# A change to a kernel

A Trainium2 kernel in raw Bass. Each change is traced through the code before it is run; then its result is given, and at the end why.

## The inputs

From the reference program:

~~~python
kernel_name = 'mk_flamingo_gated_d2_seqx_r8_1ddd31'
~~~

The reference program's inputs, by name, type and shape:

~~~text
x: float32 [8, 256, 256]
ctx_2048: float32 [8, 64, 256]
mask_1xSxS2_ff0: float32 [1, 256, 64]
g_xattn: float32 [2]
g_ffn: float32 [2]
L0_xattn_Wq: float32 [256, 2048]
L0_xattn_bq: float32 [2048]
L0_xattn_Wk: float32 [256, 512]
L0_xattn_bk: float32 [512]
L0_xattn_Wv: float32 [256, 512]
L0_xattn_bv: float32 [512]
L0_xattn_Wo: float32 [2048, 256]
L0_xattn_qn_w: float32 [128]
L0_xattn_kn_w: float32 [128]
L0_ffn_wq: float32 [256, 2048]
L0_ffn_bq: float32 [2048]
L0_ffn_wk: float32 [256, 2048]
L0_ffn_bk: float32 [2048]
L0_ffn_wv: float32 [256, 2048]
L0_ffn_bv: float32 [2048]
L0_ffn_wo: float32 [2048, 256]
L0_ffn_bo: float32 [256]
L0_ffn_ln1_w: float32 [256]
L0_ffn_ln1_b: float32 [256]
L0_ffn_ln2_w: float32 [256]
L0_ffn_ln2_b: float32 [256]
L0_ffn_w_gate: float32 [256, 4]
L0_ffn_we1: float32 [4, 256, 256]
L0_ffn_be1: float32 [4, 256]
L0_ffn_we2: float32 [4, 256, 256]
L0_ffn_be2: float32 [4, 256]
L1_xattn_wq: float32 [256, 2048]
L1_xattn_wk: float32 [256, 512]
L1_xattn_wv: float32 [256, 512]
L1_xattn_wo: float32 [2048, 256]
L1_xattn_wk_ctx: float32 [256, 512]
L1_xattn_wv_ctx: float32 [256, 512]
L1_xattn_q_norm_w: float32 [128]
L1_xattn_k_norm_w: float32 [128]
L1_ffn_gate_w: float32 [704, 256]
L1_ffn_up_w: float32 [704, 256]
L1_ffn_down_w: float32 [256, 704]
L1_ffn_gate_s: float32 [704]
L1_ffn_up_s: float32 [704]
L1_ffn_down_s: float32 [256]
~~~

## The kernel

This version passes the check below. Parts that the changes do not touch are left out, as marked.

~~~python
from collections import namedtuple
from contextlib import ExitStack
import numpy as np
import concourse.bass as bass
from concourse import mybir
F32 = mybir.dt.float32
F32R = mybir.dt.float32r
ALU = mybir.AluOpType
ACT = mybir.ActivationFunctionType
AX = mybir.AxisListType
P = 128
B, S, D = 8, 256, 256
SC = 64
T = S // P
KD = D // P
HD = 128
NH, NKV = 16, 4
G = 4
HG = NH // G
GW = HG * HD
E = 4
NI = G * B
# ... lines 23 to 29 left out
H2 = HD // 2
# ... lines 31 to 34 left out
def pos(n):
    return max(n, 0) if isinstance(n, int) else n
# ... lines 37 to 43 left out
def build(nc, d, out, spill, stop=99):
    ctx = ExitStack()
    with ctx:
        def lasting_sem(name):
            return ctx.enter_context(nc.semaphore(name))
# ... lines 49 to 56 left out
        def sb(name, shape, dt=F32, where=ctx):
            return where.enter_context(nc.sbuf_tensor(name, shape, dt))
        pA = psum("pA", [P, 2, 512])
# ... lines 60 to 74 left out
        bar = lasting_sem("bar")
# ... lines 76 to 90 left out
        def stream_sp(sp, raw_in, split_done, src, cw, step, s, first=0):
            sp.wait_ge(split_done, pos(step - 1))
            sp.dma_start(RAW[:, s, 0:cw], src[ds(step - first)].rearrange("a p c -> p a c")
                         ).then_inc(raw_in[s], 16)
        def split(pool, raw_in, split_hi, split_done, cw, step, s, slot):
# ... lines 96 to 98 left out
            hi = Wh[slot][:, ds(col, cw)]
            pool.tensor_copy(hi, raw).then_inc(split_hi, 1)
            pool.wait_ge(split_hi, step + 1)
            pool.tensor_tensor(Wl[slot][:, ds(col, cw)], raw, hi.bitcast(F32),
                               ALU.subtract).then_inc(split_done, 1)
        c_half, c_tanh, out_done = (lasting_sem(x) for x in ("c_half", "c_tanh", "out_done"))
# ... lines 105 to 107 left out
        nmr = sb("nmr", [P, B, T])
        bst1 = sb("bst1", [P, 2, T, 6])
        lgs = sb("lgs", [P, B * T, E])
        wg = sb("wg", [P, KD, E])
# ... lines 112 to 118 stand in the diff
        def row_norm(name, scope, xn=None, first=0, keep=0):
            s_bs, s_st, s_p, s_rs, s_xn = (sem(f"{name}_{x}") for x in ("bst", "stats", "pool", "rstd", "xn"))
            bst = sb(name + "_bst", [P, 2, T, 6], F32, scope)
            if xn is None:
# ... lines 123 to 130 left out
            def inverse(e, b):
                e.wait_ge(s_st, b - first + 1)
                e.tensor_scalar(rstd[:, 0, b, :], mv[:, 0, b, :, 1], 1e-5, 1.0, ALU.add, ALU.mult).then_inc(s_p, 1)
# ... lines 134 to 151 left out
        n1 = {x: lasting_sem("n1_" + x) for x in
              ("ld", "bst", "stats", "pool", "coef", "spill", "xn", "tr", "xa", "hi", "lo", "r1")}
        def first_stats(e, b):
            for t in range(T):
                e.bn_stats(bst1[:, b % 2, t, :], R[:, T * b + t, :]).then_inc(n1["bst"], 1)
            e.wait_ge(n1["bst"], T * b + T)
            for t in range(T):
                ins = e.bn_aggr(mv[:, 0, b, t, :], bst1[:, b % 2, t, :])
            ins.then_inc(n1["stats"], 1)
        def first_coefficients(e, b):
# ... lines 162 to 164 left out
            def step(ins, last=False):
                nonlocal done
                done += 1
                ins.then_inc(n1["pool"], 1)
                e.wait_ge(n1["pool"], done)
            e.wait_ge(n1["stats"], b + 1)
# ... lines 171 to 178 left out
            e.tensor_scalar(x, x, -1.0, None, ALU.mult).then_inc(n1["coef"], 1)
        def first_rows(e, b, xn):
            e.wait_ge(n1["coef"], b + 1)
# ... lines 182 to 184 left out
            ins.then_inc(n1["xn"], 1)
        def first_turn(e, b, xn, bank):
            e.wait_ge(n1["xn"], b + 1)
# ... lines 188 to 196 left out
        def first_high(e, b, xa):
            e.activation(XTh[:, :, columns(b)], xa, ACT.Copy).then_inc(n1["hi"], 1)
        def first_low(e, b, xa):
            e.wait_ge(n1["hi"], b + 1)
            e.tensor_tensor(XTl[:, :, columns(b)], xa, XTh[:, :, columns(b)].bitcast(F32), ALU.subtract
                            ).then_inc(n1["lo"], 1)
# ... lines 203 to 227 left out
        def folded_high(e, q, step, s, slot):
# ... lines 229 to 233 left out
            e.activation(Wh[slot][:, ds(c * CW_X0, CW_X0)], RAW[:, s, 0:CW_X0], ACT.Copy).then_inc(q["hi"], 1)
# ... lines 235 to 245 left out
        def first_stage(name, q, norm, xn, cT, wkv, kb, ss, KTh, KTl, VT, Ah, Al, bk, bv, wcol, mask):
# ... lines 247 to 251 left out
            def sp(e):
# ... lines 253 to 263 left out
                e.dma_start(bv[:, :], d["x0_bv"]).then_inc(q["cb"], 16)
# ... lines 265 to 274 left out
                for j, n in enumerate(("ln1_w", "ln1_b", "ln2_w", "ln2_b")):
                    e.dma_start(lnp[:, j, :], d["f0_" + n]).then_inc(n1["ld"], 16)
# ... lines 277 to 281 left out
            def pe(e):
# ... lines 283 to 300 left out
                def weights_of(h):
                    e.wait_ge(q["split"], h + 1)
# ... lines 303 to 305 left out
                def norm_tr(b):
                    e.wait_ge(q["one"], 1)
                    e.wait_ge(q["nlo"], pos(b - 1))
                    norm.turn(e, b, bank(b)).then_inc(q["tr"], 1)
# ... lines 310 to 388 left out
            def dve(e):
# ... lines 390 to 399 left out
                def low(b):
                    e.wait_ge(q["nhi"], b + 1)
                    e.tensor_tensor(XTl[:, :, columns(b)], halves_of(bank(b)), XTh[:, :, columns(b)].bitcast(F32),
                                    ALU.subtract).then_inc(q["nlo"], 1)
                def keys_low(c):
                    e.wait_ge(q["te"], c + 1)
# ... lines 406 to 438 left out
            def pool(e):
                def inverse(c):
                    e.wait_ge(q["sq"], c + 1)
                    e.tensor_scalar(ss[:, c, :], ss[:, c, :], 1.0 / HD, 1e-6, ALU.mult, ALU.add).then_inc(q["p"], 1)
# ... lines 443 to 476 left out
        def self_constants(e):
            c, done = f0_tiles, f0_q["const"]
            e.dma_start(c.cosd[:, :], d["cosd"]).then_inc(done, 16)
            e.dma_start(c.sind[:, :], d["sind"]).then_inc(done, 16)
            e.dma_start(c.mask[:, :], d["mask_f0"]).then_inc(done, 16)
            e.dma_start(c.bo[:, :], d["f0_bo"].partition_broadcast(P)).then_inc(done, 16)
            e.dma_start(c.bqk[:, :, :].rearrange("p a n -> p (a n)"), d["f0_bqk"]).then_inc(done, 16)
            e.dma_start(wg[:, :, :].rearrange("p k e -> p (k e)"), d["w_gate"]).then_inc(done, 16)
            e.dma_start(c.bv[:, 0, :], d["f0_bv"][0:GW].partition_broadcast(P)).then_inc(f0_q["bias0"], 16)
        def self_proj_qk(e, i, n):
            o, b, g = pA[:, n % 2, :], slice((i % B) * S, (i % B + 1) * S), i // 8
            for a in range(2):
                h = 2 * (n // 2) + a
                for k in range(KD):
                    at = KD * GW * (n % 2) + k * GW + h * HD
                    w = slice(at, at + HD)
                    xh, xl = XTh[:, k, b], XTl[:, k, b]
                    e.matmul(o[:, a * S:(a + 1) * S], Wh[g % 2][:, w], xh, start=(k == 0), stop=False)
                    e.matmul(o[:, a * S:(a + 1) * S], Wh[g % 2][:, w], xl, start=False, stop=False)
                    ins = e.matmul(o[:, a * S:(a + 1) * S], Wl[g % 2][:, w], xh, start=False, stop=(k == KD - 1))
            ins.then_inc(f0_q["proj"], 1)
# ... lines 498 to 514 left out
        def cross_attention_0():
# ... lines 516 to 519 left out
            VT = sb("x0_VT", [P, NKV, B * SC], F32, x0)
            bv = sb("x0_bv", [P, NKV], F32, x0)
# ... lines 522 to 551 left out
            xa = [VT[:, 2, :].rearrange("p (k n) -> p k n", k=KD), sb("x0_xa", [P, KD, S], F32, x0)[:, :, :]]
# ... lines 553 to 558 left out
            UNITS = (2 * G - 1) * HG
            def half_and_head(u):
                return u // HG + 1, u % HG
            def sp(e):
# ... lines 563 to 573 left out
                def spill_rows(b):
                    e.wait_ge(q["acc"], 25 + b)
                    e.dma_start(spill[:, T * b:T * b + T, :], R[:, T * b:T * b + T, :]).then_inc(n1["spill"], 16)
# ... lines 577 to 580 left out
            def pool(e):
                def vs(i):
                    j = i // 2
                    e.wait_ge(q["vw"], 2 * j)
                    src = VT[:, ds(i // B), ds((i % B) * SC, P)]
                    e.tensor_copy(VSh[:, :], src).then_inc(q["vhi"], 1)
                    e.wait_ge(q["vhi"], j + 1)
                    e.tensor_tensor(VSl[:, :], src, VSh[:, :].bitcast(F32), ALU.subtract).then_inc(q["vs"], 1)
                def norms(i, s):
                    e.wait_ge(q["sq"], T * i + T)
                    e.wait_ge(q["s1"], pos(i - 1))
                    e.tensor_scalar(rq[:, s], ssq[:, :, :], HD * 1e-6, None, ALU.add).then_inc(q["rqa"], 1)
# ... lines 593 to 595 left out
                def body(i, s, nxt):
                    first, last = i == 0, i == NI - 1
# ... lines 598 to 602 left out
                    if nxt:
                        low_w(e, q["hi"], q["split"], CW_F0, i, s, 0)
                    else:
                        low_w(e, q["hi"], q["split"], CW_X0, i, s, (i // 8 + 1) % 2)
                    if i + 1 < 24 and (i + 1) % 8 < len(BASE):
                        folded(e, q, i + 1, 1 - s)
                    if s == 1 and not last:
                        vs(i + 1)
                    if not (i >= NI - 2):
# ... lines 612 to 619 stand in the diff
            def pe(e):
                def proj(i, s, t):
                    e.wait_ge(q["split"], pos(i - 2))
                    slot = (i // 8) % 2
                    e.wait_ge(q["sq"], pos(T * (i - 1) + t + 1))
                    for k in range(KD):
# ... lines 626 to 630 left out
                        ins = three(e, pA[:, t, :].rearrange("p (c n) -> p c n", c=HG), x_part(XTh, i, k, t),
                                    x_part(XTl, i, k, t), wh, wl, k == 0, k == KD - 1)
                    ins.then_inc(q["proj"], 1)
                def vw(i, hp):
                    e.wait_ge(q["vs"], i // 2 + 1)
                    e.wait_ge(q["split"], i)
                    slot = (i // 8) % 2
                    e.wait_ge(q["vwe"], i + hp)
                    if i == 30 and hp == 0:
                        e.wait_ge(n1["xa"], 2)
# ... lines 641 to 643 left out
                def unit(u):
                    j, h = half_and_head(u)
                    e.wait_ge(q["split"], pos(8 * (j // 2 - 1) + h + 1) if j > 1 else 0)
                    e.wait_ge(q["al"], pos(u - 1))
                    key_weights(e, j, h, KTh, KTl, pT[:, u % 2, :]).then_inc(q["ap"], 1)
                def scores(i):
# ... lines 650 to 656 left out
                    ins.then_inc(q["sc"], 1)
# ... lines 658 to 667 left out
                def out_proj(i, s):
                    e.wait_ge(q["pte"], i + 1)
                    e.wait_ge(q["vwe"], pos((i - s if not isinstance(i, int) else 2 * (i // 2)) + 2))
                    e.wait_ge(q["acc"], i)
# ... lines 672 to 676 left out
                def turn(i, b):
                    e.wait_ge(q["vwe"], i + 1)
                    e.wait_ge(n1["xa"], b)
                    first_turn(e, b, xn[:, b % 2], pO).then_inc(n1["tr"], 1)
                def body(i, s, nxt):
                    first, last = i == 0, i == NI - 1
                    if first:
                        for t in range(T):
                            proj(0, 0, t)
                        for t in range(T):
                            proj(1, 1, t)
# ... lines 688 to 693 stand in the diff
                        vw(i, 0)
                    if two_more:
                        proj(i + 2, s, 0)
                    if i + 1 < UNITS:
                        unit(i + 1)
                    if s == 0:
                        vw(i, 1)
                    if two_more:
                        proj(i + 2, s, 1)
                    if not last:
# ... lines 704 to 711 stand in the diff
                    if not first and not last:
                        out_proj(i - 1, 1 - s)
                def next_proj(n):
                    e.wait_ge(q["sq"], T * NI)
                    e.wait_ge(q["split"], NI - 4)
                    e.wait_ge(n1["lo"], 1)
# ... lines 718 to 723 stand in the diff
                    j, h = half_and_head(u)
                    e.wait_ge(q["ap"], u + 1)
                    e.wait_ge(q["sc"], pos(HB * (j - 1)) if j > 1 else 0)
                    e.activation(of_head(Ah[j % 2], h), by_batch(pT[:, u % 2, :]), ACT.Copy).then_inc(q["ah"], 1)
                def squares(i, s, t):
                    e.wait_ge(q["proj"], T * i + t + 1)
                    e.wait_ge(q["rqa"], i)
                    for h in range(HG):
                        x = pA[:, t, h * HD:(h + 1) * HD]
# ... lines 733 to 737 left out
                def vw_ev(i, hp):
                    e.wait_ge(q["vw"], i + hp + 1)
                    e.wait_ge(q["f"], pos(i - 2))
                    for r in range(2):
                        for par in range(2):
                            ins = e.activation(VW[par * SC:(par + 1) * SC, i // 2 % 2, r, hp, :],
                                               pO[r * SC:(r + 1) * SC, par * D:(par + 1) * D], ACT.Copy)
                    ins.then_inc(q["vwe"], 1)
                def body(i, s, nxt):
                    first, last = i == 0, i == NI - 1
# ... lines 748 to 752 left out
                    if s == 0:
                        vw_ev(i, 0)
                    e.wait_ge(q["proj"], T * i)
                    if nxt:
# ... lines 757 to 762 stand in the diff
                    if not (i >= NI - 2):
                        squares(i + 2, s, 0)
                    if i in (29, 31):
                        take_turn(i - 29)
# ... lines 767 to 770 left out
                    e.activation(PT[:, s, :, :], pS[:, 1, :].rearrange("p (a n) -> p a n", a=2), ACT.Copy
# ... lines 772 to 776 left out
                def take_turn(b):
                    e.wait_ge(n1["tr"], b + 1)
                    e.wait_ge(n1["lo"], pos(b - 1))
                    if b == 0:
                        e.wait_ge(n1["ld"], 64)
                    first_affine(e, xa[b % 2], pO).then_inc(n1["xa"], 1)
# ... lines 783 to 788 stand in the diff
                    j, h = half_and_head(u)
                    e.wait_ge(q["ah"], u + 1)
                    e.tensor_tensor(of_head(Al[j % 2], h), by_batch(pT[:, u % 2, :]),
                                    of_head(Ah[j % 2], h).bitcast(F32), ALU.subtract).then_inc(q["al"], 1)
                def softmax(i, s):
                    e.wait_ge(q["sc"], i + 1)
# ... lines 795 to 801 left out
                    for t in range(T):
                        ins = e.tensor_tensor(PB[:, t], PB[:, t], bc(mask[:, t, :], 1, HG), ALU.add)
# ... lines 804 to 809 left out
                    if i >= 2:
                        add_out(i - 2)
                    if i + 1 < UNITS:
                        unit_low(i + 1)
                    e.wait_ge(q["ex"], i + 1)
                    e.tensor_reduce(sm[:, :, :], PB[:, :, :, :], AX.X, ALU.add).then_inc(q["sm"], 1)
# ... lines 816 to 820 left out
                def add_out(i):
                    e.wait_ge(q["f"], i + 1)
                    e.wait_ge(q["acc"], i)
                    r = R[:, ds(T * (i % 8), T), :]
                    e.scalar_tensor_tensor(r, pF[:, :].rearrange("p (t n) -> p t n", t=T), tanhg[:, 0:1], r,
                                           ALU.mult, ALU.add).then_inc(q["acc"], 1)
                def body(i, s, nxt):
                    first, last = i == 0, i == NI - 1
# ... lines 829 to 834 stand in the diff
                    if 27 <= i < 31:
                        b = i - 27
                        if b >= 2:
# ... lines 838 to 847 stand in the diff
            return opening, Phase(sp, pool, act, dve, pe)
        opening, cross0 = cross_attention_0()
        x0.close()
        def self_attention(name, scope, w_here, cw_here, w_next, cw_next):
            NQ, NT = 6, 4
            SW, OFF, WID, MASK = 3 * P, (0, P), (P, S), (slice(P, S), slice(0, S))
# ... lines 854 to 864 stand in the diff
            rs = sb(name + "_rs", [P, HG, T], F32, scope)
            PT = sb(name + "_PT", [P, 2, SW], F32, scope)
            OTh = sb(name + "_OTh", [P, 2, HG, S], F32R, scope)
            OTl = sb(name + "_OTl", [P, 2, HG, S], F32R, scope)
            spare = RB[:, 0]
            xa = spare[:, 2 * T:4 * T, :].rearrange("p (u k) n -> p u k n", u=2)
# ... lines 871 to 877 stand in the diff
            raw_in = [q["raw0"], q["raw1"]]
            bias_in = [q["bias0"], q["bias1"]]
            turns = []
            for i in range(NI):
                late = [i - 27] * (i >= 27)
                turns += [("p", i, 0)] + [("first", i + 3)] * (1 <= i <= 4) + [("norm", b) for b in late] + [("p", i, 1), ("p", i, 2)]
                turns += [("gate", b) for b in late] + [("p", i, 3)]
            turns += [(x, b) for b in (5, 6, 7) for x in ("norm", "gate")]
# ... lines 886 to 891 stand in the diff
                                ).then_inc(bias_in[g % 2], 16)
                for i in range(NI):
                    g = i // 8
                    if i % 8 == 1 and g < G - 1:
                        e.wait_ge(q["taken"], NQ * 8 * g)
                        biases(g + 1)
                    if g == G - 1:
                        stream_sp(e, raw_in, q["split"], w_next, cw_next, i, i % 2, 24)
                    else:
                        stream_sp(e, raw_in, q["split"], w_here[8:32], cw_here, i, i % 2)
                phase_end(e, name)
            def pe(e):
                def proj(i, n):
                    c, g = NQ * i + n, i // 8
                    if g:
                        e.wait_ge(q["split"], 8 * (g - 1) + (2, 4, 2, 4, 6, 6)[n])
                    e.wait_ge(q["taken"], pos(c - 1))
                    if n == 0 and 4 <= i < B:
                        e.wait_ge(n1["lo"], i + 1)
                    if n >= 4:
# ... lines 912 to 915 left out
                        ins.then_inc(q["proj"], 1)
                        return
                    self_proj_qk(e, i, n)
                def scores(i, h):
                    e.wait_ge(q["rope"], NT * i + 2 * (h // 2) + 2)
                    e.wait_ge(q["sct"], pos(HG * i + h - 1))
# ... lines 922 to 924 left out
                    ins.then_inc(q["sc"], 1)
                def p_tr(i, h):
                    c = at_p(i, h)
                    e.wait_ge(q["pn"], HG * i + h + 1)
                    e.wait_ge(q["te"], pos(c - 1))
# ... lines 930 to 932 left out
                    ins.then_inc(q["tr"], 1)
                def attend(i, h):
                    e.wait_ge(q["te"], at_p(i, h) + 1)
                    e.wait_ge(q["ot"], HG * i + h)
                    if h == 0:
                        e.wait_ge(q["taken"], NQ * i + NQ)
                    v = slice(h * HD, (h + 1) * HD)
                    e.matmul(pO[:, 0:S], V[:, i % 2, 0, v], PT[:, h % 2, 0:S], start=True, stop=False)
                    e.matmul(pO[:, P:S], V[:, i % 2, 1, v], PT[:, h % 2, S:S + P], start=False, stop=True
                             ).then_inc(q["pv"], 1)
                def out_proj(i, t):
                    g = i // 8
                    e.wait_ge(q["ot"], HG * i + HG)
                    e.wait_ge(q["split"], 8 * g)
                    e.wait_ge(q["acc"], i)
# ... lines 948 to 954 left out
                def first_tr(b):
                    c = place["first", b]
                    e.wait_ge(q["te"], c - 1)
                    first_turn(e, b, xn1, pT[:, c % 2, :]).then_inc(q["tr"], 1)
                def norm_tr(b):
                    c = place["norm", b]
                    e.wait_ge(q["te"], c - 1)
                    norm.turn(e, b, pT[:, c % 2, :]).then_inc(q["tr"], 1)
                def logits(b):
                    c = place["gate", b]
                    e.wait_ge(q["te"], c)
                    for t in range(T):
                        for k in range(KD):
                            ins = e.matmul(pT[:, c % 2, t * E:(t + 1) * E], xa[:, b % 2, k, t * P:(t + 1) * P],
                                           wg[:, k, :], start=(k == 0), stop=(k == KD - 1))
                    ins.then_inc(q["tr"], 1)
                e.wait_ge(q["const"], 96)
                def next_up(c):
                    e.wait_ge(q["taken"], NQ * NI)
# ... lines 974 to 980 stand in the diff
                proj(1, 1)
                scores(0, 1)
                proj(1, 2)
                for i in range(NI):
# ... lines 985 to 988 left out
                    if one:
                        proj(j, 3)
# ... lines 991 to 997 left out
                    if one:
                        proj(j, 4)
# ... lines 1000 to 1016 left out
                    if two:
                        proj(k, 1)
# ... lines 1019 to 1023 left out
                    if two:
                        proj(k, 2)
# ... lines 1026 to 1029 left out
                norm_tr(6)
                out_proj(NI - 1, 1)
                logits(6)
                norm_tr(7)
                logits(7)
# ... lines 1035 to 1054 stand in the diff
                    e.wait_ge(q["pv"], pos(HG * i + h - 1))
                    e.activation(PT[:, h % 2, :], pT[:, c % 2, 0:SW], ACT.Copy).then_inc(q["te"], 1)
                def exp(i, h):
                    e.wait_ge(q["sct"], HG * i + h + 1)
                    for t in range(T):
                        x = PB[:, h, OFF[t]:OFF[t] + WID[t]]
                        ins = e.activation(x, x, ACT.Exp, scale=-1.0, bias=nm[:, h, t:t + 1],
                                           accum_out=sm[:, h, t:t + 1])
                    ins.then_inc(q["ex"], 1)
                def normalise(i, h):
                    e.wait_ge(q["rs"], HG * i + h + 1)
                    for t in range(T):
                        x = PB[:, h, OFF[t]:OFF[t] + WID[t]]
                        ins = e.activation(x, x, ACT.Copy, scale=rs[:, h, t:t + 1])
                    ins.then_inc(q["pn"], 1)
                def o_ev(i, h):
                    e.wait_ge(q["pv"], HG * i + h + 1)
                    e.wait_ge(q["f"], pos(i - 1))
                    e.activation(OTh[:, i % 2, h, :], pO[:, 0:S], ACT.Copy).then_inc(q["oth"], 1)
                def first_ev(b):
                    c = place["first", b]
                    e.wait_ge(q["tr"], c + 1)
                    e.wait_ge(n1["lo"], b)
                    first_affine(e, xa1, pT[:, c % 2, :]).then_inc(q["te"], 1)
                def first_norm(b):
                    e.wait_ge(n1["coef"], b + 1)
                    e.wait_ge(n1["xn"], b + 1)
                    e.wait_ge(n1["spill"], 16 * (b + 1))
                    for t in range(T):
                        x = R[:, T * b + t, :]
                        ins = e.activation(x, x, ACT.Identity, scale=rstd[:, 1, b, t:t + 1], bias=nmr[:, b, t:t + 1])
                    ins.then_inc(n1["r1"], 1)
                def norm_ev(b):
                    c = place["norm", b]
                    e.wait_ge(q["tr"], c + 1)
                    e.wait_ge(q["nlo"], pos(b - 1))
                    for k in range(KD):
                        ins = e.activation(xa[:, b % 2, k, :], pT[:, c % 2, k * S:(k + 1) * S], ACT.Identity,
                                           scale=lnp[:, 2, k:k + 1], bias=lnp[:, 3, k:k + 1])
                    ins.then_inc(q["te"], 1)
                def norm_high(b):
                    e.wait_ge(q["te"], place["norm", b] + 1)
                    e.activation(XTh[:, :, columns(b)], xa[:, b % 2], ACT.Copy).then_inc(q["nhi"], 1)
                def logits_ev(b):
                    c = place["gate", b]
                    e.wait_ge(q["tr"], c + 1)
# ... lines 1101 to 1109 stand in the diff
                normalise(0, 0)
                exp(0, 1)
                swapped(1, 2)
                for i in range(NI):
                    j, k = i + 1, i + 2
# ... lines 1115 to 1124 left out
                    if one:
                        swapped(j, 3)
# ... lines 1127 to 1129 left out
                    if 1 <= i <= 4:
                        e.wait_ge(q["te"], place["first", i + 3] + 1)
# ... lines 1132 to 1147 left out
                    if two:
                        swapped(k, 1)
# ... lines 1150 to 1154 left out
                    if two:
                        swapped(k, 2)
                    o_ev(i, 3)
                for b in (5, 6, 7):
                    norm_ev(b)
                    norm_high(b)
                    logits_ev(b)
                phase_end(e, name)
# ... lines 1163 to 1184 stand in the diff
                        e.wait_ge(q["tr"], at_p(i - 1, h) + 1)
                    for t in range(T):
                        x = slice(OFF[t], OFF[t] + WID[t])
                        ins = e.tensor_tensor_reduce(PB[:, h, x], pS[:, h % 2, x], mask[:, MASK[t]],
                                                     -float(HD) ** -0.5, 1e38, ALU.add, ALU.min,
                                                     nm[:, h, t:t + 1])
                    ins.then_inc(q["sct"], 1)
# ... lines 1192 to 1199 left out
                def w_high(i):
                    g = i // 8
                    e.wait_ge(raw_in[i % 2], 16 * (i // 2 + 1))
                    e.wait_ge(q["proj"], NQ * 8 * g)
                    e.wait_ge(q["f"], pos(i - 1))
                    cw = cw_next if g == G - 1 else cw_here
                    e.tensor_copy(Wh[(g + 1) % 2][:, ds((i % 8) * cw, cw)], RAW[:, i % 2, 0:cw]
                                  ).then_inc(q["hi"], 1)
# ... lines 1208 to 1210 left out
                def add_out(i):
                    e.wait_ge(q["f"], i + 1)
                    e.wait_ge(q["acc"], i)
                    if i < B:
                        e.wait_ge(n1["r1"], i + 1)
                    elif i < 2 * B:
                        e.wait_ge(q["bo"], i - B + 1)
                    r = R[:, T * (i % 8):T * (i % 8) + T, :]
                    e.tensor_tensor(r, pF[:, :].rearrange("p (t n) -> p t n", t=T), r, ALU.add
                                    ).then_inc(q["acc"], 1)
                def add_bias(b):
                    e.wait_ge(q["acc"], b + 1)
                    r = R[:, T * b:T * b + T, :]
                    e.tensor_tensor(r, r, bc(bo[:, :], 1, T), ALU.add).then_inc(q["bo"], 1)
                def norm_rows(b):
                    if b >= 2:
                        e.wait_ge(q["tr"], place["norm", b - 2] + 1)
                    else:
                        e.wait_ge(q["rope"], NT * 8 * (G - 1))
                    norm.rows(e, b)
                def norm_low(b):
# ... lines 1232 to 1238 stand in the diff
                recip(0, 0)
                soft(0, 1)
                take(1, 1)
                recip(0, 1)
                take(1, 2)
                for i in range(NI):
# ... lines 1245 to 1251 left out
                    if one:
                        take(j, 3)
                        take(j, 4)
# ... lines 1255 to 1260 left out
                    if i < 4:
                        if i:
                            e.wait_ge(q["tr"], place["first", i + 3] + 1)
# ... lines 1264 to 1283 left out
                    if i >= 25:
                        e.wait_ge(q["acc"], i)
# ... lines 1286 to 1294 left out
                e.wait_ge(q["acc"], NI)
# ... lines 1296 to 1300 left out
            def pool(e):
                e.wait_ge(q["const"], 96)
                def rotate(i, n):
# ... lines 1304 to 1306 left out
                    e.wait_ge(q["sw"], m + 1)
                    e.tensor_tensor(y, y, bc(sind[:, :], 1, 2), ALU.mult).then_inc(q["swm"], 1)
                    e.wait_ge(q["swm"], m + 1)
                    e.wait_ge(q["rb"], 2 * NT * g + 2 * n + 2)
                    e.tensor_tensor(y, y, RB[:, g % 2, 2 * n:2 * n + 2, :], ALU.add).then_inc(q["swb"], 1)
                    e.wait_ge(q["swb"], m + 1)
                    e.wait_ge(q["taken"], NQ * i + n + 1)
                    e.tensor_tensor(x, x, y, ALU.add).then_inc(q["rope"], 1)
# ... lines 1315 to 1340 left out
        def cross_head(scope, KT, tables):
            cosT, sinT, cosk, sink = tables
            NU, NT = 3, 3
# ... lines 1344 to 1351 left out
            qT = sb("x1_qT", [P, HG, S], F32, scope)
            kT = sb("x1_kT", [P, 2, 2 * SC + S], F32, scope)
# ... lines 1354 to 1358 left out
            q = {x: lasting_sem("x1_" + x) for x in names}
# ... lines 1360 to 1369 left out
            def bank_free(e, c):
                e.wait_ge(q["te"], pos(c - 1))
                if c >= 2 and turns[c - 2][0] == "p":
                    e.wait_ge(q["pl"], HG * turns[c - 2][1] + turns[c - 2][2] + 1)
                if c >= 2 and turns[c - 2][0] == "norm":
                    e.wait_ge(q["nlo"], turns[c - 2][1] + 1)
# ... lines 1376 to 1383 left out
            def proj_kv(e, i):
                g = i // 8
                if g:
                    e.wait_ge(q["split"], 8 * (g - 1) + 5)
# ... lines 1388 to 1394 left out
                ins.then_inc(q["proj"], 1)
            def proj_q(e, i, t):
                g = i // 8
                if g:
                    e.wait_ge(q["split"], 8 * (g - 1) + 4)
# ... lines 1400 to 1407 left out
                ins.then_inc(q["proj"], 1)
            def q_tr(e, i, t):
                c = at_qk(i, t)
                bank_free(e, c)
                e.wait_ge(q["rope"], NT * i + 2 + t)
# ... lines 1413 to 1415 left out
                ins.then_inc(q["tr"], 1)
            def k_tr(e, i):
                c = at_qk(i, 2)
                bank_free(e, c)
                e.wait_ge(q["rope"], NT * i + 1)
                for t in range(T):
                    ins = e.transpose(pT[:, c % 2, (1 - t) * P:(2 - t) * P], KR[:, i % 2, t, :], ident[:, :])
                ins.then_inc(q["tr"], 1)
            def take_kv(e, i):
                e.wait_ge(q["proj"], NU * i + 1)
                e.wait_ge(q["pv"], pos(PR * (i - 2)))
# ... lines 1427 to 1429 left out
                e.activation(Vh[:, i % 3, :, :], x[:, :, 1, :], ACT.Copy).then_inc(q["kv"], 1)
# ... lines 1431 to 1437 left out
            def q_ev(e, i, t):
                c = at_qk(i, t)
                e.wait_ge(q["tr"], c + 1)
                e.wait_ge(q["sc"], HG * i)
                e.activation(qT[:, :, t * P:(t + 1) * P], pT[:, c % 2, :].rearrange("p (h n) -> p h n", h=HG),
                             ACT.Copy).then_inc(q["te"], 1)
            def k_ev(e, i):
                c = at_qk(i, 2)
                e.wait_ge(q["tr"], c + 1)
                e.wait_ge(q["sc"], pos(HG * (i - 1)))
                e.activation(kT[:, i % 2, SC:SC + S], pT[:, c % 2, 0:S], ACT.Copy).then_inc(q["te"], 1)
            def take_q(e, i, t):
                b = pA[:, (NU * i + 1 + t) % 2, :]
                e.wait_ge(q["proj"], NU * i + t + 2)
# ... lines 1452 to 1486 left out
                e.tensor_tensor(QR[:, t, :], QR[:, t, :], t2[:, t, :], ALU.add).then_inc(q["rope"], 1)
# ... lines 1488 to 1499 left out
        def cross_attention_1(scope, head, KT, VC, mask, w_here, cw_here, w_next, cw_next):
# ... lines 1501 to 1503 left out
            NU, NT = 3, 3
# ... lines 1505 to 1706 left out
            def dve(e):
# ... lines 1708 to 1733 left out
                def add_out(i):
                    e.wait_ge(q["f"], i + 1)
                    e.wait_ge(q["acc"], i)
                    r = R[:, T * (i % 8):T * (i % 8) + T, :]
                    e.scalar_tensor_tensor(r, pF[:, :].rearrange("p (t n) -> p t n", t=T), tanhg[:, 2:3], r,
                                           ALU.mult, ALU.add).then_inc(q["acc"], 1)
# ... lines 1740 to 1843 left out
        def experts(scope, head, KT, VC, kn, tables, mask):
# ... lines 1845 to 1847 left out
            NU = B * E
# ... lines 1849 to 2188 left out
        def feed_forward(scope):
# ... lines 2190 to 2284 left out
            def pool(e):
                def add(i):
                    e.wait_ge(q["y"], i + 1)
                    r = R[:, ds(T * i, T), :]
                    e.tensor_tensor(r, r, y[:, :, :], ALU.add).then_inc(q["acc"], 1)
# ... lines 2290 to 2377 left out
def layout(v):
# ... lines 2379 to 2414 left out
    bqk = np.concatenate([col(a[f0 + "bq"]), col(a[f0 + "bk"])], 1)
# ... lines 2416 to 2468 left out
~~~

## The check

Each version is built for the chip and then run in the instruction-level simulator with its race detector on. The run must end, and the outputs must be finite and agree with the reference within bounds. A version can fail by a data race, a semaphore race, a deadlock, NaN or inf, wrong values, a read of memory that it has not written, or a refusal by the build. The simulator fills memory that was never written with NaN and refuses most reads of bytes that still belong to an earlier tile. The race detector takes semaphore waits and drains, with what follows from them, as order. Queue order serves between TensorE's matmuls and transposes, except in the row-tile case below; on another engine it does not order a compute instruction's write after an earlier compute instruction's read, whatever the distance. It also counts as data races, when nothing orders them, two engines on one PSUM bank and 32-partition quadrant, reads included; two matmuls from different row tiles of one tiling mode into one bank and quadrant; and two Pool instructions in which different Q7 cores both read or both write the same 16 partitions, the cores being counted from each operand's start partition. A wait on an engine's compute instruction covers its earlier compute instructions. Most reads of SBUF or PSUM bytes last written under another tensor's name are refused, padding included.

## Change 1, to the kernel above

~~~diff
--- before.py
+++ after.py
@@ -112,7 +112,8 @@
         be1 = sb("be1", [P, E * D // P])
         ff_gs = sb("ff_gs", [P, FM])
         ff_us = sb("ff_us", [P, FM])
-        f0_q = {x: lasting_sem("f0_" + x) for x in ("const", "bias0", "proj", "taken")}
+        f0_q = {x: lasting_sem("f0_" + x) for x in ("const", "bias0", "proj", "taken", "sw", "rb")}
+        f0_ahead = {}
         moe_q = {x: lasting_sem("moe_" + x) for x in ("up", "hlo")}
         ff_up = {x: lasting_sem("ff_" + x) for x in ("scales", "gu", "h")}
         before = sb("before", [P, E, E])
@@ -612,8 +613,8 @@
                         norms(i + 2, s)
                     if i >= 26:
                         first_coefficients(e, i - 26)
-                    if i in (29, 31):
-                        for b in (i - 29, i - 28):
+                    if i == 29:
+                        for b in (0, 1):
                             first_low(e, b, xa[b % 2])
                 in_order(e, NI, body, 24)
                 phase_end(e, name)
@@ -688,6 +689,9 @@
                         unit(0)
                         scores(0)
                     two_more = not (i >= NI - 2)
+                    if last:
+                        next_proj(0)
+                        next_proj(1)
                     if i in (29, 31):
                         turn(i, i - 29)
                     if s == 0:
@@ -704,8 +708,6 @@
                         scores(i + 1)
                     else:
                         out_proj(i - 1, 1 - s)
-                        next_proj(0)
-                        next_proj(1)
                     p_tr(i)
                     if i in (29, 31):
                         turn(i, i - 28)
@@ -718,6 +720,8 @@
                     self_proj_qk(e, 0, n)
                 in_order(e, NI, body, 24)
                 out_proj(NI - 1, (NI - 1) % 2)
+                e.wait_ge(f0_q["taken"], 1)
+                self_proj_qk(e, 0, 2)
                 phase_end(e, name)
             def act(e):
                 def unit_high(u):
@@ -757,6 +761,14 @@
                         high_w(e, raw_in, q["hi"], CW_F0, i, s, 0)
                     else:
                         folded_high(e, q, i, s, (i // 8 + 1) % 2)
+                    if last:
+                        e.wait_ge(f0_q["const"], 96)
+                        e.wait_ge(q["sc"], 28)
+                        e.wait_ge(q["ap"], UNITS)
+                        e.wait_ge(q["split"], 28)
+                        f0_ahead["swapped_bias"](e, 0, 0)
+                        f0_ahead["swapped_bias"](e, 0, 1)
+                        f0_ahead["swapped"](e, 0, 0)
                     exp(i)
                     if i + 1 < UNITS:
                         unit_high(i + 1)
@@ -783,6 +795,7 @@
                     e.wait_ge(n1["xa"], b + 1)
                     first_high(e, b, xa[b % 2])
                 in_order(e, NI, body, 24)
+                f0_ahead["swapped"](e, 0, 1)
                 phase_end(e, name)
             def dve(e):
                 def unit_low(u):
@@ -829,6 +842,8 @@
                     if first:
                         unit_low(0)
                     softmax(i, s)
+                    if last:
+                        add_out(i - 1)
                     if i >= 26:
                         e.wait_ge(q["acc"], i - 1)
                         first_stats(e, i - 26)
@@ -838,10 +853,16 @@
                             e.wait_ge(n1["tr"], b - 1)
                         first_rows(e, b, xn[:, b % 2])
                     if last:
-                        for x in (i - 1, i):
-                            add_out(x)
-                            e.wait_ge(q["acc"], x + 1)
-                            first_stats(e, x - 24)
+                        e.wait_ge(f0_q["const"], 96)
+                        e.wait_ge(q["ap"], UNITS)
+                        f0_ahead["take"](e, 0, 0)
+                        e.wait_ge(q["acc"], i)
+                        first_stats(e, i - 25)
+                        first_low(e, 2, xa[0])
+                        add_out(i)
+                        first_low(e, 3, xa[1])
+                        e.wait_ge(q["acc"], i + 1)
+                        first_stats(e, i - 24)
                 in_order(e, NI, body, 24)
                 phase_end(e, name)
             close_phase(name)
@@ -854,11 +875,11 @@
             WK, WV, WO = KD * GW, 2 * KD * GW, 3 * KD * GW
             HP = HG // 2
             cosd, sind, mask, bqk, bv, bo = f0_tiles
-            RB = sb(name + "_RB", [P, 2, 2 * NT, S], F32, scope)
             sw = sb(name + "_sw", [P, NT, 2, S], F32, scope)
             qT = sb(name + "_qT", [P, 2, HG, S], F32, scope)
             kT = sb(name + "_kT", [P, 2, HG, S], F32, scope)
             V = sb(name + "_V", [P, 2, T, GW], F32, scope)
+            RB = sb(name + "_RB", [P, 2, 2 * NT, S], F32, scope)
             PB = sb(name + "_P", [P, HG, SW], F32, scope)
             nm = sb(name + "_nm", [P, HG, T], F32, scope)
             sm = sb(name + "_sm", [P, HG, T], F32, scope)
@@ -871,7 +892,7 @@
             xn1 = sb(name + "_xn1", [P, T, D], F32, scope)
             xa1 = sb(name + "_xa1", [P, KD, S], F32, scope)
             norm = row_norm("n2", scope, spare[:, 0:2 * T, :].rearrange("p (u t) n -> p u t n", u=2))
-            names = ("bo", "nhi", "nlo", "raw0", "raw1", "hi", "split", "sw", "swm", "swb", "rb", "rope", "tr", "te", "sc", "sct",
+            names = ("bo", "nhi", "nlo", "raw0", "raw1", "hi", "split", "swm", "swb", "rope", "tr", "te", "sc", "sct",
                      "ex", "rs", "pn", "pv", "oth", "ot", "f", "acc", "bias1")
             q = {x: sem(f"{name}_{x}") for x in names}
             q.update(f0_q)
@@ -886,6 +907,39 @@
             place = {x: c for c, x in enumerate(turns)}
             def at_p(i, h):
                 return place["p", i, h]
+            def swapped_part(e, i, n):
+                m = NT * i + n
+                e.wait_ge(q["proj"], NQ * i + n + 1)
+                e.wait_ge(q["rope"], pos(m - NT + 1))
+                for r in range(2):
+                    src, dst = slice(r * H2, (r + 1) * H2), slice((1 - r) * H2, (2 - r) * H2)
+                    ins = e.activation(sw[dst, n, :, :], pA[src, n % 2, :].rearrange("p (a n) -> p a n", a=2),
+                                       ACT.Copy)
+                ins.then_inc(q["sw"], 1)
+            def swapped_bias_part(e, g, n):
+                e.wait_ge(q["rope"], pos(NT * 8 * (g - 1)))
+                for a in range(2):
+                    h = g * HG + 2 * (n // 2) + a
+                    e.activation(RB[:, g % 2, 2 * n + a, :], sind[:, :], ACT.Copy,
+                                 scale=bqk[:, 2 + n % 2, h:h + 1]).then_inc(q["rb"], 1)
+            def taken_part(e, i, n):
+                if n < 4:
+                    e.wait_ge(q["sw"], NT * i + n + 1)
+                    e.wait_ge(q["sc"], pos(HG * (i - 1)))
+                    x = (kT if n % 2 else qT)[:, i % 2, 2 * (n // 2):2 * (n // 2) + 2, :]
+                    for a in range(2):
+                        h = (i // 8) * HG + 2 * (n // 2) + a
+                        ins = e.scalar_tensor_tensor(x[:, a, :], pA[:, n % 2, a * S:(a + 1) * S],
+                                                     bqk[:, n % 2, h:h + 1], cosd[:, :], ALU.add, ALU.mult)
+                    ins.then_inc(q["taken"], 1)
+                else:
+                    g = i // 8
+                    e.wait_ge(q["proj"], NQ * i + n + 1)
+                    e.wait_ge(bias_in[g % 2], 16 * (g // 2 + 1))
+                    e.wait_ge(q["pv"], pos(HG * (i - 1)))
+                    e.tensor_tensor(V[:, i % 2, n - 4, :], pA[:, n % 2, :], bv[:, g % 2, :], ALU.add
+                                    ).then_inc(q["taken"], 1)
+            f0_ahead.update(swapped=swapped_part, swapped_bias=swapped_bias_part, take=taken_part)
             def sp(e):
                 def biases(g):
                     e.dma_start(bv[:, g % 2, :], d["f0_bv"][g * GW:(g + 1) * GW].partition_broadcast(P)
@@ -974,7 +1028,7 @@
                     e.wait_ge(q["split"], NI - 6)
                     e.wait_ge(q["nlo"], 1)
                     experts_up(e, c)
-                for n in range(2, NQ):
+                for n in range(3, NQ):
                     proj(0, n)
                 proj(1, 0)
                 scores(0, 0)
@@ -1035,20 +1089,9 @@
                 phase_end(e, name)
             def act(e):
                 def swapped(i, n):
-                    m = NT * i + n
-                    e.wait_ge(q["proj"], NQ * i + n + 1)
-                    e.wait_ge(q["rope"], pos(m - NT + 1))
-                    for r in range(2):
-                        src, dst = slice(r * H2, (r + 1) * H2), slice((1 - r) * H2, (2 - r) * H2)
-                        ins = e.activation(sw[dst, n, :, :], pA[src, n % 2, :].rearrange("p (a n) -> p a n", a=2),
-                                           ACT.Copy)
-                    ins.then_inc(q["sw"], 1)
+                    swapped_part(e, i, n)
                 def swapped_bias(g, n):
-                    e.wait_ge(q["rope"], pos(NT * 8 * (g - 1)))
-                    for a in range(2):
-                        h = g * HG + 2 * (n // 2) + a
-                        e.activation(RB[:, g % 2, 2 * n + a, :], sind[:, :], ACT.Copy,
-                                     scale=bqk[:, 2 + n % 2, h:h + 1]).then_inc(q["rb"], 1)
+                    swapped_bias_part(e, g, n)
                 def p_ev(i, h):
                     c = at_p(i, h)
                     e.wait_ge(q["tr"], c + 1)
@@ -1101,9 +1144,9 @@
                     e.activation(lgs[:, T * b:T * b + T, :], pT[:, c % 2, 0:T * E].rearrange("p (t e) -> p t e", t=T),
                                  ACT.Copy).then_inc(q["te"], 1)
                 e.wait_ge(q["const"], 96)
-                for n in range(NT):
+                for n in (2, 3):
+                    swapped(0, n)
                     swapped_bias(0, n)
-                    swapped(0, n)
                 swapped(1, 0)
                 exp(0, 0)
                 swapped(1, 1)
@@ -1163,22 +1206,7 @@
             def dve(e):
                 e.wait_ge(q["const"], 96)
                 def take(i, n):
-                    if n < 4:
-                        e.wait_ge(q["sw"], NT * i + n + 1)
-                        e.wait_ge(q["sc"], pos(HG * (i - 1)))
-                        x = (kT if n % 2 else qT)[:, i % 2, 2 * (n // 2):2 * (n // 2) + 2, :]
-                        for a in range(2):
-                            h = (i // 8) * HG + 2 * (n // 2) + a
-                            ins = e.scalar_tensor_tensor(x[:, a, :], pA[:, n % 2, a * S:(a + 1) * S],
-                                                         bqk[:, n % 2, h:h + 1], cosd[:, :], ALU.add, ALU.mult)
-                        ins.then_inc(q["taken"], 1)
-                    else:
-                        g = i // 8
-                        e.wait_ge(q["proj"], NQ * i + n + 1)
-                        e.wait_ge(bias_in[g % 2], 16 * (g // 2 + 1))
-                        e.wait_ge(q["pv"], pos(HG * (i - 1)))
-                        e.tensor_tensor(V[:, i % 2, n - 4, :], pA[:, n % 2, :], bv[:, g % 2, :], ALU.add
-                                        ).then_inc(q["taken"], 1)
+                    taken_part(e, i, n)
                 def soft(i, h):
                     e.wait_ge(q["sc"], HG * i + h + 1)
                     if i:
@@ -1232,7 +1260,7 @@
                     e.wait_ge(q["nhi"], b + 1)
                     e.tensor_tensor(XTl[:, :, columns(b)], xa[:, b % 2], XTh[:, :, columns(b)].bitcast(F32),
                                     ALU.subtract).then_inc(q["nlo"], 1)
-                for n in range(NQ):
+                for n in range(1, NQ):
                     take(0, n)
                 soft(0, 0)
                 take(1, 0)
~~~

### Trace

1. Hunks in order.
- `f0_q` gains "sw" and "rb" as lasting semaphores; `f0_ahead` is an empty dict.
- Cross pool: `first_low` for b = 0, 1 stays at i == 29; b = 2, 3 leave Pool.
- Cross PE: `next_proj(0)`, `next_proj(1)` move to the head of the last body (pA banks 0 and 1); after `out_proj(31)`, a wait taken >= 1 and `self_proj_qk(e, 0, 2)` (bank 0).
- Cross act, i = 31: waits on const, sc, ap, split; RB[:, 0, 0:4], sw[:, 0]; after the loop sw[:, 1].
- Cross dve, i = 31: `add_out(30)` earlier, `take(0, 0)` into qT, `first_low(2)`, `first_low(3)`, stats 6 and 7 reordered.
- f0: RB allocated after V; three helpers hoisted; PE starts at n = 3, act at n = 2, 3, DVE at n = 1.

2. Projection counts. `self_proj_qk` raises proj to 1, 2, 3 in the cross phase, and f0's PE starts with `proj(0, 3)`, which waits taken >= 2. `take(0, 0)` gives taken = 1, and DVE in f0 continues from n = 1. act makes sw 1 and 2 ahead, then `swapped(0, 2)` waits proj >= 3. The rb count is 4 ahead and 8 after n = 2, 3. All counts meet their old values.

3. PSUM. Is pA free at the head of body 31? `next_proj` keeps `e.wait_ge(q["sq"], T * NI)` = 64, raised by act's `squares` of unit 31 in body 29. Bank 0 is rewritten by n = 2 only after taken >= 1, and that take itself waited sw >= 1, so both readers of bank 0 are finished. act reads bank 0 and DVE reads it only after sw, so they do not meet in that bank. Closed.

4. Weights. n = 0, 1, 2 use slot 0 with columns below 2 * KD * GW = 2048. CW_F0 is not printed; the wait split >= 28 is the one these projections had before, and n = 2 uses heads 2 and 3 in the same q columns as n = 0. Closed.

5. Can the last bodies deadlock? act at i = 31 waits f0 proj >= 1. PE reaches `next_proj(0)` after body 30, whose `scores(31)` comes before; lo >= 1 comes from Pool body 29. DVE `softmax(31)` then needs ex = 32, which follows act's swap. `add_out(30)` needs f = 31 from PE `out_proj(30)`, which needs acc 30 from `add_out(29)` inside `softmax(31)`. `first_low(2)` needs hi = 3 from `take_turn(2)`, fed by `turn(31, 2)`. `add_out(31)` needs f = 32 and PE's acc 31 is there. No cycle in the printed lines. The const wait needs SP to issue `self_constants` before the spill that waits acc 31; SP's order is left out, so this rests there.

6. Stats buffer. `first_stats(6)` rewrites bst1[:, 0] after the reads of b = 4. The wait acc >= 31 names `add_out(30)`, which DVE issues after body 30, so it covers them. `first_stats(7)` rewrites bst1[:, 1] after b = 5; acc >= 32 names `add_out(31)`, issued later than those reads. R rows 6 and 7 are also covered. Closed.

7. SBUF under new names. sw, qT and RB lie over closed x0 tiles. act waits sc >= 28, ap >= UNITS = (2*4-1)*4 = 28 and split >= 28; DVE waits ap >= 28 before qT. ap = 28 implies the key-weight matmuls of every unit are done, and sc = 28 that scores 24 to 27 are. The exact x0 offsets are left out, so the overlay cannot be totalled. sw is fully written in [:, 0] by both halves; its reader is in f0. rope, sc and pv waits evaluate to 0.

8. Semaphore lo. In the cross phase it now has two raising engines: Pool for b = 0, 1 and DVE for b = 2, 3. Which waits use it? `take_turn(b)` has `e.wait_ge(n1["lo"], pos(b - 1))`: 1 for b = 2 and 2 for b = 3. The second protects xa[1], which Pool's `first_low(1)` reads and `first_affine` for b = 3 rewrites.
Is DVE's increment for b = 2 ordered after Pool's for b = 1? `first_low(2)` waits `n1["hi"] >= 3`. By the line numbers, `take_turn` starts at 777, its `first_affine` is line 782, and lines 783 and 784 are `e.wait_ge(n1["xa"], b + 1)` and `first_high(...)`. So hi = 3 is raised inside `take_turn(2)`, which has waited only lo >= 1, before `take_turn(3)` waits lo >= 2.

9. Is there another path from Pool's second lo to DVE? Pool body 29 runs low_w (split 30), vs(30), norms(31), coefficients 3 (coef 4), then `first_low(0)`, `first_low(1)`. After them Pool raises only split 31, 32 and coef 5, 6.
- SP: `stream_sp` for step 31 waits split >= 30, which is before `first_low`.
- PE: `vw(30, ...)` waits split >= 30 and vs >= 16, both earlier; `next_proj` waits split >= 28 and lo >= 1; `turn` waits xa and xn.
- DVE: `first_rows(3)` waits coef >= 4, earlier; `take` waits f0 semaphores; norms' results for unit 31 are earlier too.
- act's new waits name split 28.
No printed wait orders `first_low(1)` before DVE's `first_low(2)`.

10. The trip by hand: Pool completes b = 0, lo = 1. act runs `take_turn(2)`, hi = 3. DVE subtracts b = 2 and raises lo. If Pool is still at b = 1, lo = 2 comes from Pool's first and DVE's first, and `take_turn(3)` writes xa[1] while Pool may be reading it. Before the change both increments came from Pool in order, so 2 could mean only b = 1. The other lo waits close: `next_proj`'s lo >= 1 precedes `turn(31, 2)` on PE, hence DVE's increments, and f0's waits of 5 and more come after the phase end.

11. Weighing. Counts, banks, stats and the engine cycle close; the SP order and overlay offsets are left out. The open fault is the wait for lo >= 2 in `take_turn(3)`, which Pool's increment for b = 1 or DVE's for b = 2 can meet. Whatever the timing, these increments have no order in the printed lines. The forecast is a semaphore race, with the xa[1] data race behind it as second.

Verdict before the run: it fails with a semaphore race (chance of passing: 27 in 100).

### Result

The version failed with a semaphore race.

~~~text
SemaphoreRace: DVE (I-10425) increments semaphore 125:n1_lo from 2 to 3 and is not ordered after Activation (I-4582)'s wait for it >= 2, which can be met by Pool (I-947) (incremented it to 2) and also by this update: on hardware the wait may pass after either.
~~~

## Trying a fix

Steps 8 to 10 found this fault. The wait for `n1_lo` >= 2 is `take_turn(3)` on Activation (I-4582). Pool (I-947) is `first_low(1)`, and DVE (I-10425), from 2 to 3, is `first_low(2)`. The repair must order DVE's first increment after both of Pool's; `lo` has no other mixed increments before the phase end.

~~~diff
--- before.py
+++ after.py
@@ -859,4 +859,5 @@
                         e.wait_ge(q["acc"], i)
                         first_stats(e, i - 25)
+                        e.wait_ge(n1["lo"], 2)
                         first_low(e, 2, xa[0])
                         add_out(i)
~~~

Before DVE's first increment only Pool raises `lo`, so the new wait can be met only by `first_low(0)` and `first_low(1)`. DVE's increments then follow the ones that `take_turn(3)` counts, which also protects `xa[1]`. Pool's pair belongs to body 29 and needs nothing from DVE's last steps, so a deadlock is unlikely. No total changes. The remaining risk is a hidden second fault: the overlay of `sw`, `qT` and `RB` on x0 tiles, or left-out SP order. Chance of passing: 77 in 100.

The patched version passed the check.

The run confirms that the added wait on DVE removes the semaphore race; the patched version was not run on a chip. It cures the fault and gives up only the overlap of Pool's `first_low(1)` with DVE's `first_low(2)` and what DVE issues after it. The cause says "`lo` has no other mixed increments", but `first_low(e, 3, xa[1])` is a second DVE increment; the same wait covers it. The cause's "must order" is too strong: an order behind act's wait would also do.

## Why change 1 failed

The message gives part of the rule: an increment that could also meet a wait must be ordered after it. An order after the increments which the wait counted serves as well. Before the change all four increments were Pool's, in Pool's own order.

A chip could be harmed: the Trainium skill's architecture page says that engines synchronize only through semaphores, and a late Pool could still be reading `xa[1]` while `first_affine` rewrites it. That outcome was not run.

The trace in hindsight. The forecast was right, by the right cause. Steps 8 to 10 decided it.

Step 4 is false in "the wait split >= 28 is the one these projections had before": n = 0 and 1 had it through `next_proj`, but n = 2 was issued by f0's `proj(0, 2)`, where `if g:` skips the split wait at g = 0. Its "in the same q columns as n = 0" is false too: `h * HD` gives heads 2 and 3 other columns of the same q block.

Step 9 is false in "raises only split 31, 32 and coef 5, 6": `step` in `first_coefficients` also raises `n1["pool"]`. Its printed waits are Pool's own, so the conclusion stands.

Step 10 is false in "f0's waits of 5 and more": `first_ev` also waits `e.wait_ge(n1["lo"], b)` at b = 4, so they start at 4.

Steps 5 and 7 rest on left-out SP order and x0 offsets; the patched version keeps those lines and passed, which settles both doubts for the check. The second fault, on `xa[1]`, is absent there, since a count of 2 again means that Pool's b = 1 is done.

To carry over. When some increments of a counting semaphore move to a second engine, check each wait value against every mix of the two engines' increments, and look for an order that keeps the new engine's increments behind the waits meant for the old one, or behind the increments that those waits count.
